# A change to a kernel

A Trainium2 kernel in raw Bass. Each change is traced through the code before it is run; then its result is given, and at the end why.

## The inputs

From the reference program:

~~~python
kernel_name = 'mk_adaln_ffn_d2_seqx_r8_3db213'
~~~

The reference program's inputs, by name, type and shape:

~~~text
x: float32 [128, 32, 256]
itok_B_0_7: int32 [128]
fside_8xS_0: float32 [8, 32]
itok_B_0_6: int32 [128]
L0_cond_weights: float32 [8, 32, 32]
L0_ffn_gate_w: float32 [8, 256]
L0_ffn_w1: float32 [8, 176, 256]
L0_ffn_w2: float32 [8, 256, 176]
L0_ffn_w3: float32 [8, 176, 256]
L0_ffn_sw1: float32 [352, 256]
L0_ffn_sw2: float32 [256, 352]
L0_ffn_sw3: float32 [352, 256]
L1_cond_W: float32 [256, 256]
L1_cond_A: float32 [8, 16, 256]
L1_cond_Bm: float32 [8, 256, 16]
L1_cond_scalings: float32 [8]
L1_ffn_w_gating: float32 [2, 256, 1024]
L1_ffn_w_linear: float32 [1024, 256]
~~~

## The kernel

This version passes the check below. Parts that the changes do not touch are left out, as marked.

~~~python
from contextlib import ExitStack
import numpy as np
import concourse.bass as bass
from concourse import mybir
F32 = mybir.dt.float32
F32R = mybir.dt.float32r
BF16 = mybir.dt.bfloat16
F16 = mybir.dt.float16
F8 = mybir.dt.float8e4
I32 = mybir.dt.int32
ALU = mybir.AluOpType
ACT = mybir.ActivationFunctionType
AX = mybir.AxisListType
P = 128
BATCH, CH, D = 128, 32, 256
TOK = BATCH * CH
TILES = TOK // P
GT = 4
GTOK = GT * P
GROUPS = TILES // GT
BPT = P // CH
E, INNER = 8, 176
# ... lines 23 to 28 stand in the diff
HID = 1024
HC = HID // P
SLOT_TILES = 2 * TILES + E
PAIRS = SLOT_TILES // 2
USED_TILES = 2 * TILES + E - 1
# ... lines 34 to 39 left out
EARLY = GROUPS - 2
ENTRIES = 2 * TILES
# ... lines 42 to 45 left out
TROW = CH + 1
C_ID, C_LOW, C_BLK, _, C_ADAPTER, _, C_DESC, C_EXCL, C_J = 0, 128, 256, 260, 261, 262, 264, 272, 336
C_PACK = C_J + P
C_TOKEN = C_PACK + SLOT_TILES
# ... lines 50 to 56 stand in the diff
def adaln_ffn(nc, front_in, adapters, consts, table, x, gate, sw13, sw2, rw13, rw2, l1w, scal, wgate, wlin, out, kept, slots_out):
    x_t = x.rearrange("(g j p) f -> g p j f", j=GT, p=P)
    out_t = out.rearrange("(g j p) f -> g p j f", j=GT, p=P)
    kept_t = kept.rearrange("(g j p) f -> g p j f", j=GT, p=P)
    slots_out_t = slots_out.rearrange("(t p) f -> p t f", p=P)
    ctx = ExitStack()
    with ctx:
        base = [(nc.sbuf_base + 63) // 64 * 64]
        def at(name, shape, dt, place=None):
            place = base if place is None else place
            size = int(np.prod(shape[1:])) * mybir.dt.size(dt)
            t = nc.alloc_sbuf_tensor_at(name, shape, dt, offset=place[0])
            place[0] += (size + 63) // 64 * 64
            return t
        def sem(name):
            return ctx.enter_context(nc.semaphore(name))
        def psum(name, shape, dt=F32):
            return ctx.enter_context(nc.psum_tensor(name, shape, dt))
        cst = at("cst", [P, C_COLS], F32)
        xres = at("xres", [P, TILES, D], F32)
        prob = at("prob", [P, 2, TILES], F32)
        slot = at("slot", [P, 2, TILES], I32)
        perm = at("perm", [P, SLOT_TILES], I32)
        amask = at("amask", [P, BATCH], F32)
        tword = at("tword", [1, WORDS], I32)
# ... lines 82 to 94 stand in the diff
        assert early[0] <= base[0], (early[0], base[0])
        w13l = at("w13l", [P, E, KC * SHARED], F32R)
        swst = at("swst", [P, KC * 2 * SHARED], F32, [base[0]])
        sw2st = at("sw2st", [P, 3 * D], F32, [base[0] + 8 * KC * SHARED])
# ... lines 99 to 101 left out
        w13raw = at("w13raw", [P, E, KC * SHARED], F32, [after_routed - 8 * 2 * D * E - 4 * KC * SHARED * E])
        w2raw = at("w2raw", [P, E, 2 * D], F32, [after_routed - 4 * 2 * D * E])
        xt_at = base[0]
        xtT = at("xtT", [P, GROUPS - 1, KC, GTOK], F32)
# ... lines 106 to 109 left out
        xtL = at("xtL", [P, GROUPS - 2, KC, GTOK], F32R, [xt_at])
# ... lines 111 to 114 left out
        sw13h = at("sw13h", [P, KC, 2 * SHARED], F32R, top)
        sw13l = at("sw13l", [P, KC, 2 * SHARED], F32R, top)
        sw2h = at("sw2h", [SC, 3, D], F32R, top)
# ... lines 118 to 146 left out
        def xtr_of(g):
            return xtr[:, g] if g < GROUPS - 1 else xtr_last[:, :, :]
        def xT_of(g):
            return xtT[:, g] if g < GROUPS - 1 else xtT_last[:, :, :]
        def x_hi_of(i):
            return xsh[:, i % 2 if i <= EARLY else 0]
# ... lines 153 to 166 left out
        r1 = at("r1", [P, TILES, E], F32, pq)
# ... lines 168 to 172 left out
        s1 = at("s1", [P, TILES], F32, pq)
# ... lines 174 to 213 left out
        assert q[0] <= after_routed
        bank = [psum(f"bank{i}", [P, 512]) for i in range(8)]
        S = {}
        def s(name):
# ... lines 218 to 225 stand in the diff
                     "xr_T xr_hi xr_split up_done silr_ready hr_ready hr_T hr_hi hr_split y_done y_kept "
                     "l1_in l1_hi w_cast l1_ready y_stored "
                     "comb_a comb_done xm_T xm_hi xm_split xa_done xa_m xa_hi xa_split H_done h8_ready "
                     "gate_done up2_done gel_ready ff1_ready act_ready act8_ready down_done ob_ready fin_ready last_ready").split():
            s(name)
        x_first = [sem(f"x_first{h}") for h in range(2)]
        x_in = [sem(f"x_in{g}") for g in range(GROUPS)]
# ... lines 233 to 236 left out
        y_out = [sem(f"y_out{k}") for k in range(2)]
        st_in = [sem(f"st_in{k}") for k in range(2)]
        first_in = [sem(f"first_in{j}") for j in range(GT)]
        yg_in = [sem(f"yg_in{k}") for k in range(2)]
# ... lines 241 to 248 stand in the diff
        def _(sp):
            sp.dma_start(tabr[:, :, :].rearrange("p j e -> p (j e)"), table).then_inc(s("table_in"), 16)
            sp.dma_start(xres[:, 0:2, :], x_t[0][:, 0:2, :]).then_inc(x_first[0], 16)
            def load_x(g):
                sp.dma_start(xres[:, g * GT:(g + 1) * GT, :], x_t[g]).then_inc(x_in[g], 16)
            def load_expert(e):
                for raw, src in ((w13raw, rw13), (w2raw, rw2)):
                    sp.dma_start(raw[:, e, :], src[:, e, :]).then_inc(rw_in[e], 16)
            def keep(g):
                sp.wait_ge(s("xt_ready"), g * GT + GT)
                sp.dma_start(kept_t[g], xtr_of(g)).then_inc(kept_early if g < GROUPS - 2 else kept_late, 16)
            for g in range(1, 4):
                load_x(g)
            keep(0)
            load_x(4)
            sp.dma_start(swst[:, :], sw13).then_inc(s("sw_in"), 16)
            keep(1)
            load_x(5)
            sp.dma_start(sw2st[:, :], sw2).then_inc(s("sw_in"), 16)
            keep(2)
# ... lines 269 to 277 stand in the diff
            sp.wait_ge(s("r_perm"), 1)
            sp.wait_ge(s("u_done"), EARLY * 3)
            sp.wait_ge(s("xs_split"), EARLY + 1)
            sp.dma_start(l1st[:, :, :], l1w).then_inc(s("l1_in"), 16)
# ... lines 282 to 295 left out
            for g in range(GROUPS - 1):
                sp.wait_ge(s("fin_ready"), g * 2 + 2)
                sp.dma_start(out_t[g], fin[:, g % 2]).then_inc(o_out[g % 2], 16)
            for n, (j0, j1, _) in enumerate(LAST):
                sp.wait_ge(s("last_ready"), n + 1)
                sp.dma_start(out_t[GROUPS - 1][:, j0:j1, :], fin[:, 1, j0:j1, :]).then_inc(o_out[1], 16)
            sp.wait_ge(o_out[0], 16 * GROUPS // 2)
            sp.wait_ge(o_out[1], 16 * (GROUPS // 2 - 1 + len(LAST)))
        @block.gpsimd
        def _(pool):
            pool.memset(onesb[:, :], 1.0).then_inc(s("c_prep"), 1)
# ... lines 307 to 312 stand in the diff
                    ins = pool.tensor_tensor(lo[:, e, :], raw[:, e, :], hi[:, e, :].bitcast(F32), ALU.subtract)
                ins.then_inc(s("rw_split_pool"), 1)
            pool.wait_ge(s("r_digits"), 1)
            for c in range(POOL_PLACES):
                t = c % TILES
                if c % 28 == 0:
                    pool.wait_ge(s("u_done"), (c // 28 + 1) * 3)
                pool.tensor_scalar(places[:, c, :], cst[:, C_J:C_J + SLOT_TILES], placef[:, c:c + 1],
                                   cst[:, C_TOKEN + t:C_TOKEN + t + 1], ALU.is_equal, ALU.mult).then_inc(s("r_places"), 1)
            pool.wait_ge(s("r_perm"), 1)
            pool.wait_ge(kept_early, 16 * (GROUPS - 2))
# ... lines 324 to 363 left out
            for g in range(GROUPS):
                if g >= 1:
                    final(g - 1)
                if g + 2 < GROUPS:
                    gather(g + 2)
        @block.scalar
        def _(act):
            act.dma_start(front[:, :], front_in).then_inc(s("front_in"), 16)
            act.dma_start(xres[:, 2:GT, :], x_t[0][:, 2:GT, :]).then_inc(x_first[1], 16)
            act.dma_start(cst[:, 0:C_BLK], consts[:, 0:C_BLK]).then_inc(s("shapes_in"), 16)
            act.dma_start(gatew[:, :, :], gate).then_inc(s("gate_in"), 16)
            act.dma_start(cst[:, C_BLK:C_COLS], consts[:, C_BLK:C_COLS]).then_inc(s("const_in"), 16)
# ... lines 376 to 413 stand in the diff
                act.wait_ge(s("g_done"), i * 3 + c + 1)
                if c >= 2:
                    act.wait_ge(s("h_ready"), i * 3 + c - 1)
                act.activation(sil[0:rows, b, :], bank[b][0:rows, :], ACT.Silu).then_inc(s("sil_ready"), 1)
            def shared_h_hi(i, c, buffers=hidden_s, first=False):
                _, hsf, hsh, _ = buffers
                b, rows = c % 2, SCH[c][1]
# ... lines 421 to 423 left out
                act.activation(hsh[0:rows, c, :], hsf[0:rows, b, :], ACT.Copy).then_inc(s("hh_ready"), 1)
# ... lines 425 to 429 left out
                        token_places(*between[c])
            def routed_weight_hi(i):
                act.wait_ge(rw_in[i], 32)
                act.activation(w13h[:, i, :], w13raw[:, i, :], ACT.Copy)
# ... lines 434 to 439 stand in the diff
            routed_weight_hi(1)
            shared_h_hi(0, 0, first=True)
            act.wait_ge(s("m_sub"), 1)
            act.activation(r2[:, :, :], r1[:, :, :], ACT.Exp).then_inc(s("m_exp"), 1)
            shared_act(0, chunks=(1, 2))
            shared_x_hi(2)
            routed_weight_hi(2)
            act.wait_ge(kept_late, 16 * 2)
            def token_places(c0, c1):
                for c in range(c0, c1):
                    t = c % TILES
                    act.wait_ge(s("r_equal"), c - POOL_PLACES + 1)
                    act.activation(places[:, c, :], places[:, c, :], ACT.Copy, scale=cst[:, C_TOKEN + t:C_TOKEN + t + 1]
                                   ).then_inc(s("r_scaled"), 1)
            shared_act(1)
            shared_x_hi(3)
# ... lines 456 to 467 left out
            def routed_x_hi(i, k):
                act.wait_ge(s("xr_T"), i + 1)
                n = tiles_of(i) * KC * P
                act.activation(xgh[:, k, 0:n], bank[3 - k][:, 0:n], ACT.Copy).then_inc(s("xr_hi"), 1)
# ... lines 472 to 482 left out
            def routed_y(i, k, first=False):
# ... lines 484 to 487 left out
                act.activation(yr[:, k, 0:n], bank[5 + k][:, 0:n], ACT.Copy).then_inc(s("y_kept"), 1)
# ... lines 489 to 496 left out
            def second_hi(q):
                act.wait_ge(s("l1_in"), 16)
                act.activation(l1h[:, q, :], l1st[:, q, :], ACT.Copy).then_inc(s("l1_hi"), 1)
# ... lines 500 to 511 left out
            def x_hi(g, first=False):
# ... lines 513 to 515 left out
                for c in range(KC):
                    act.activation(xmh[:, c, :], bank[4 + c][:, :], ACT.Copy).then_inc(s("xm_hi"), 1)
            def xa_hi(g):
                act.wait_ge(s("xa_m"), g + 1)
                act.activation(xah[:, :], xaf[:, :], ACT.Copy).then_inc(s("xa_hi"), 1)
            def gelu(g, c, first=False):
# ... lines 522 to 527 left out
                act.activation(ff1[:, b, :], bank[2 + b][:, :], ACT.Copy).then_inc(s("ff1_ready"), 1)
            def down_out(g, h, first=False):
# ... lines 530 to 532 left out
                act.activation(ob[:, 2 * h:2 * h + 2, :].rearrange("p a b -> p (a b)"), bank[6 + h][:, :],
                               ACT.Copy).then_inc(s("ob_ready"), 1)
            def last_out():
                g = GROUPS - 1
                act.wait_ge(s("fin_ready"), g * 2)
                for n, (j0, j1, b) in enumerate(LAST):
                    act.wait_ge(s("down_done"), g * 2 + n + 1)
                    act.activation(ob[:, j0:j1, :].rearrange("p a b -> p (a b)"),
                                   bank[b][:, 0:(j1 - j0) * D], ACT.Copy).then_inc(s("ob_ready"), 1)
# ... lines 542 to 555 left out
            for g in range(1, GROUPS - 1):
                ffn(g)
            ffn(GROUPS - 1, last=True)
        @block.vector
        def _(dve):
            links = [0]
            def link(ins):
                links[0] += 1
                ins.then_inc(s("c_link"), 1)
# ... lines 565 to 571 stand in the diff
                link(dve.tensor_tensor(prod[:, 0:t1 - t0], *picks(t0, t1), ALU.mult))
                dve.tensor_reduce(wrow[:, t0:t1, :].rearrange("p t j -> p (t j)"),
                                  prod[:, 0:t1 - t0].rearrange("p t j e -> p (t j) e"), AX.X, ALU.add
# ... lines 575 to 604 stand in the diff
                    dve.tensor_tensor(sw13l[:, k, :], swst[:, k * 2 * SHARED:(k + 1) * 2 * SHARED],
                                      sw13h[:, k, :].bitcast(F32), ALU.subtract).then_inc(s("sw_split"), 1)
                else:
# ... lines 608 to 616 stand in the diff
            dve.tensor_copy(seq[:, :], cst[:, C_J:C_J + P])
            shared_weight_lo(0)
            shared_weight_lo(1)
            dve.wait_ge(s("gate_in"), 32)
            dve.wait_ge(s("ids_in"), 16)
            dve.tensor_scalar(amask[:, :], idi[:, :], cst[:, C_ADAPTER:C_ADAPTER + 1], scl[:, 0:1],
                              ALU.is_equal, ALU.mult)
# ... lines 624 to 630 left out
            def hidden_mul(i, c, buffers=hidden_s):
                sil, hsf, _, _ = buffers
                rows, b = SCH[c][1], c % 2
# ... lines 634 to 637 left out
                dve.tensor_tensor(hsf[0:rows, b, :], sil[0:rows, b, :], bank[2 + b][0:rows, :],
                                  ALU.mult).then_inc(s("h_ready"), 1)
            def hidden_lo(i, c, buffers=hidden_s):
                _, hsf, hsh, hsl = buffers
                rows, b = SCH[c][1], c % 2
                dve.wait_ge(s("hh_ready"), i * 3 + c + 1)
                dve.tensor_tensor(hsl[0:rows, c, :], hsf[0:rows, b, :], hsh[0:rows, c, :].bitcast(F32),
                                  ALU.subtract).then_inc(s("hs_split"), 1)
            def add_shared(i, halves=range(2)):
                for h in halves:
                    dve.wait_ge(s("z_done"), i * 2 + h + 1)
                    rows = xres[:, bass.ds(i * GT + 2 * h, 2), :].rearrange("p a b -> p (a b)")
                    dve.tensor_tensor(rows, rows, bank[6 + h][:, :], ALU.add).then_inc(s("z_added"), 1)
            def routed_weight_lo(i):
                dve.wait_ge(s("rw_hi"), i + 1)
                for raw, hi, lo in ((w13raw, w13h, w13l), (w2raw, w2h, w2l)):
                    ins = dve.tensor_tensor(lo[:, i, :], raw[:, i, :], hi[:, i, :].bitcast(F32), ALU.subtract)
                ins.then_inc(s("rw_split"), 1)
# ... lines 656 to 666 stand in the diff
                link(dve.tensor_tensor(hot, r3[:, :, :], over_e(s1[:, :]), ALU.is_equal))
            dve.wait_ge(s("m_sub"), 1)
            link(dve.scalar_tensor_tensor(r3[:, :, :], r1[:, :, :], 0.0, desc, ALU.is_equal, ALU.mult))
            nearest(oh1[:, :, :])
            link(dve.scalar_tensor_tensor(r3[:, :, :], oh1[:, :, :], MASKED, r1[:, :, :], ALU.mult, ALU.add))
            nearest(r3[:, :, :])
            link(dve.tensor_tensor(r3[:, :, :], r3[:, :, :], desc, ALU.mult))
# ... lines 674 to 677 left out
            link(dve.tensor_tensor(ohb[:, :, :].rearrange("p e t -> p t e"), oh1[:, :, :], oh2[:, :, :], ALU.add))
            dve.wait_ge(s("c_prep"), 3)
            dve.tensor_tensor_scan(upto[:, :, :].rearrange("p e t -> p (e t)"), segm[:, :, :].rearrange("p e t -> p (e t)"),
                                   ohb[:, :, :].rearrange("p e t -> p (e t)"), 0.0, ALU.mult, ALU.add).then_inc(s("r_ob"), 1)
# ... lines 682 to 772 left out
            one_hot_lanes(FIRST_LANES + 18, ENTRIES)
            hidden_lo(4, 2)
            routed_weight_lo(2)
            hidden_mul(5, 0)
# ... lines 777 to 785 stand in the diff
            hidden_lo(5, 1)
            hidden_mul(5, 2)
            routed_weight_lo(6)
            hidden_lo(5, 2)
            routed_weight_lo(7)
            def routed_x_lo(i, k):
                dve.wait_ge(s("xr_hi"), i + 1)
                n = tiles_of(i) * KC * P
                dve.tensor_tensor(xgl[:, k, 0:n], bank[3 - k][:, 0:n], xgh[:, k, 0:n].bitcast(F32),
                                  ALU.subtract).then_inc(s("xr_split"), 1)
            def routed_mul(i):
                for j in range(tiles_of(i)):
                    dve.wait_ge(s("silr_ready"), 2 * i + j + 1)
                    dve.tensor_tensor(hr[:, j, :], silr[:, j, 0:P], bank[j][:, INNER:INNER + P], ALU.mult)
                    dve.tensor_tensor(hr[:, 2, j * LO_AT:j * LO_AT + REST], silr[:, j, P:INNER], bank[j][:, INNER + P:2 * INNER],
                                      ALU.mult).then_inc(s("hr_ready"), 1)
            def routed_h_lo(i):
                dve.wait_ge(s("hr_hi"), 2 * i + 1)
                n = tiles_of(i)
                dve.tensor_tensor(hrl[:, 0:n, :], bank[4][:, 0:n * P].rearrange("p (a b) -> p a b", a=n),
                                  hrh[:, 0:n, 0, :].bitcast(F32), ALU.subtract).then_inc(s("hr_split"), 1)
                dve.wait_ge(s("hr_hi"), 2 * i + 2)
                spare = slice(LO_AT, LO_AT + REST)
                for j, own, other in ((0, slice(0, REST), spare), (1, spare, slice(0, REST)))[0:n]:
                    ins = dve.tensor_tensor(hrh[other, j, 1, :], bank[7][own, 0:P], hrh[own, j, 1, :].bitcast(F32), ALU.subtract)
                ins.then_inc(s("hr_split"), 1)
# ... lines 812 to 844 left out
            def combine_a(g, k, j):
                dve.scalar_tensor_tensor(ga[:, k, j, :], ga[:, k, j, :], prob[:, 0, bass.ds(g * GT + j, 1)],
                                         xres[:, bass.ds(g * GT + j, 1), :].rearrange("p a b -> p (a b)"),
                                         ALU.mult, ALU.add).then_inc(s("comb_a"), 1)
            def combine_b(g, k, j):
                dve.wait_ge(s("comb_a"), g * GT + j + 1)
                dve.scalar_tensor_tensor(xm[:, k, j, :], gb[:, k, j, :], prob[:, 1, bass.ds(g * GT + j, 1)],
                                         ga[:, k, j, :], ALU.mult, ALU.add).then_inc(s("comb_done"), 1)
            def gathered(g, k):
                dve.wait_ge(yg_in[k], g * 64 + 64 * k)
            def x_lo(g):
                for c in range(KC):
                    dve.wait_ge(s("xm_hi"), g * KC + c + 1)
                    dve.tensor_tensor(xml[:, c, :], bank[4 + c][:, :], xmh[:, c, :].bitcast(F32),
                                      ALU.subtract).then_inc(s("xm_split"), 1)
            def xa_mask(g):
                nb = GT * BPT
                dve.wait_ge(s("xa_done"), g + 1)
                dve.tensor_tensor(xaf[:, :].rearrange("p (b c) -> p b c", b=nb), bank[4][:, :].rearrange("p (b c) -> p b c", b=nb),
                                  amask[:, bass.ds(g * nb, nb)].unsqueeze(2).broadcast_to([P, nb, CH]),
                                  ALU.mult).then_inc(s("xa_m"), 1)
            def xa_lo(g):
                dve.wait_ge(s("xa_hi"), g + 1)
                dve.tensor_tensor(xal[:, :], xaf[:, :], xah[:, :].bitcast(F32), ALU.subtract).then_inc(s("xa_split"), 1)
# ... lines 869 to 873 left out
            def gated(g, c, first):
# ... lines 875 to 882 left out
                dve.tensor_tensor(actb[:, c % 4, :], gel[:, b, :], ff1[:, b, :], ALU.mult).then_inc(s("act_ready"), 1)
# ... lines 884 to 934 left out
            for g in range(1, GROUPS - 1):
                ffn(g, g % 2, False, False)
            ffn(GROUPS - 1, 1, False, True)
            dve.wait_ge(o_out[1], 16 * (GROUPS // 2 - 1))
            for n, (j0, j1, _) in enumerate(LAST):
                dve.wait_ge(s("ob_ready"), 2 * GROUPS - 1 + n)
                dve.tensor_tensor(fin[:, 1, j0:j1, :].rearrange("p a b -> p (a b)"),
                                  xm[:, 1, j0:j1, :].rearrange("p a b -> p (a b)"),
                                  ob[:, j0:j1, :].rearrange("p a b -> p (a b)"), ALU.add).then_inc(s("last_ready"), 1)
        @block.tensor
        def _(pe):
            def three(dst, ah, al, bh, bl, first, last):
                pe.matmul(dst, al, bh, start=first, stop=False, skip_group_check=True)
# ... lines 948 to 1000 stand in the diff
                          start=True, stop=False, skip_group_check=True)
                pe.wait_ge(s("c_prep"), 3)
                pe.matmul(bank[4][:, 0:TILES * E], onesb[:, :], upto[:, :, :].rearrange("p e t -> p (e t)"),
                          start=False, stop=False, skip_group_check=True)
                pe.matmul(bank[4][:, TILES * E:TILES * E + E], onesb[:, :], upto[:, :, TILES - 1:TILES].rearrange("p e t -> p (e t)"),
                          start=False, stop=True, skip_group_check=True).then_inc(s("r_rank"), 1)
            def listed(c0, c1):
                for c in range(c0, c1):
# ... lines 1009 to 1014 left out
                    ins = pe.matmul(bank[5][:, 0:SLOT_TILES], lane, places[:, c, :],
                                    start=(c == 0), stop=(c == ENTRIES - 1), skip_group_check=True)
                if c1 == ENTRIES:
                    ins.then_inc(s("r_listed"), 1)
            def shared_up(i, first=False, parts=range(6)):
                if parts[0] == 0:
                    pe.wait_ge(s("xs_split"), i + 1)
                for part in parts:
                    c, factor = part // 2, part % 2
                    r0, rows = SCH[c]
                    if c >= 2 or not first:
                        pe.wait_ge(s("h_ready" if factor else "sil_ready"), i * 3 + (c - 1 if c >= 2 else 0))
                    col = factor * SHARED + r0
                    for k in range(KC):
                        ins = three(bank[2 * factor + c % 2][0:rows, :], sw13h[:, k, col:col + rows],
                                    sw13l[:, k, col:col + rows], x_hi_of(i)[:, k, :], x_lo_of(i)[:, k, :], k == 0, k == KC - 1)
                    ins.then_inc(s("u_done" if factor else "g_done"), 1)
            def shared_down(i, buffers=hidden_s, first=False, chunks=range(3)):
# ... lines 1033 to 1035 left out
                for c in chunks:
                    rows = SCH[c][1]
                    pe.wait_ge(s("hs_split"), i * 3 + c + 1)
                    for j in range(GT):
                        ins = three(bank[6 + j // 2][:, (j % 2) * D:(j % 2 + 1) * D],
                                    hsh[0:rows, c, j * P:(j + 1) * P], hsl[0:rows, c, j * P:(j + 1) * P],
                                    sw2h[0:rows, c, :], sw2l[0:rows, c, :], c == 0 and j % 2 == 0, c == 2)
                        if c == 2 and j % 2 == 1:
# ... lines 1044 to 1053 stand in the diff
            ranks()
            for i in range(1, EARLY - 2):
                shared_up(i, parts=range(2, 6))
                shared_down(i, chunks=range(2))
                shared_up(i + 1, parts=range(2))
                shared_down(i, chunks=[2])
            shared_up(EARLY - 2, parts=range(2, 6))
            shared_down(EARLY - 2, chunks=range(2))
            shared_up(EARLY - 1, parts=[0])
            pe.wait_ge(s("m_sub"), 1)
            listed(0, 24)
            shared_up(EARLY - 1, parts=[1])
# ... lines 1066 to 1069 left out
            def routed_T(i, k, first=False):
# ... lines 1071 to 1073 left out
                for j in range(tiles_of(i)):
                    for c in range(KC):
                        col = (j * KC + c) * P
                        ins = pe.transpose(bank[3 - k][:, col:col + P], xg[:, k, j, c * P:(c + 1) * P], ident)
                ins.then_inc(s("xr_T"), 1)
            def routed_up(i, k, experts, first=False):
# ... lines 1080 to 1082 left out
                for j in range(tiles_of(i)):
                    for c in range(KC):
# ... lines 1085 to 1087 left out
                        ins = three(bank[j][:, 0:SHARED], xgh[:, k, x_at], xgl[:, k, x_at], wh, wl, c == 0, c == KC - 1)
                    ins.then_inc(s("up_done"), 1)
            def routed_hT(i, first=False):
# ... lines 1091 to 1095 left out
                ins = pe.transpose(bank[7][:, 0:P], hr[:, 2, :], ident)
                ins.then_inc(s("hr_T"), 1)
            def routed_down(i, k, experts, first=False):
# ... lines 1099 to 1107 left out
                for j in range(tiles_of(i)):
# ... lines 1109 to 1112 left out
                    ins = pe.matmul(dst, hrh[0:LO_AT + REST, j, 1, :], both, start=False, stop=True, skip_group_check=True)
                ins.then_inc(s("y_done"), 1)
# ... lines 1115 to 1140 left out
            def mid_T(g, k, first=False, tiles=range(GT)):
# ... lines 1142 to 1144 left out
                for j in tiles:
                    if first:
                        pe.wait_ge(s("comb_done"), j + 1)
                    for c in range(KC):
                        ins = pe.transpose(bank[4 + c][:, j * P:(j + 1) * P], xm[:, k, j, c * P:(c + 1) * P], ident)
                if tiles[-1] == GT - 1:
                    ins.then_inc(s("xm_T"), 1)
            def adapters_down(g):
                pe.wait_ge(s("xm_split"), (g + 1) * KC)
                for c in range(KC):
                    ins = three(bank[4][:, :], l1h[:, 2, c * P:(c + 1) * P], l1l[:, 2, c * P:(c + 1) * P],
                                xmh[:, c, :], xml[:, c, :], c == 0, c == KC - 1)
                ins.then_inc(s("xa_done"), 1)
# ... lines 1158 to 1169 left out
            def ffn_up(g, k, c, first):
# ... lines 1171 to 1175 left out
                for half, bk, done in ((0, b, "gate_done"), (1, 2 + b, "up2_done")):
                    for kk in range(KC):
                        ins = pe.matmul(bank[bk][:, :], wg8[:, kk, half, c * P:(c + 1) * P], h8[:, k, kk, :],
                                        start=(kk == 0), stop=(kk == KC - 1))
                    ins.then_inc(s(done), 1)
            def ffn_down(g, half, first, chunks=range(HC)):
                if chunks[0] == 0:
                    if not first:
                        pe.wait_ge(s("ob_ready"), g * 2)
                    elif half == 0:
                        pe.wait_ge(s("z_added"), 2 * GROUPS)
                pe.wait_ge(s("act8_ready"), g * HC + (chunks[-1] + 1 if half == 0 else HC))
                for c in chunks:
                    for j in range(2 * half, 2 * half + 2):
                        ins = pe.matmul(bank[6 + half][:, (j % 2) * D:(j % 2 + 1) * D], act8[:, c, j * P:(j + 1) * P],
                                        wl8[:, c, :], start=(c == 0 and j % 2 == 0), stop=(c == HC - 1),
                                        skip_group_check=True)
                if chunks[-1] == HC - 1:
                    ins.then_inc(s("down_done"), 1)
# ... lines 1195 to 1207 left out
            def last_down():
# ... lines 1209 to 1223 left out
                for c in range(HC):
                    ins = product(c, 3, 5, 0)
                ins.then_inc(s("down_done"), 1)
# ... lines 1227 to 1243 left out
            for g in range(1, GROUPS - 1):
                ffn(g, g % 2)
            ffn(GROUPS - 1, 1, last=True)
def _constants():
    c = np.zeros((P, C_COLS), np.float32)
    p = np.arange(P)
    c[:, C_ID:C_ID + P] = np.eye(P)
    c[:, C_LOW:C_LOW + P] = p[:, None] < p[None, :]
    c[:, C_ADAPTER] = p // 16
# ... lines 1253 to 1259 stand in the diff
    k = a.shape[-2] // parts
    a = a.reshape(*a.shape[:-2], k, parts, a.shape[-1])
    return np.moveaxis(a, -2, 0)
def kernel(x, itok_B_0_7, fside_8xS_0, itok_B_0_6, L0_cond_weights, L0_ffn_gate_w, L0_ffn_w1, L0_ffn_w2, L0_ffn_w3,
# ... lines 1264 to 1267 left out
    f = np.float32
    sw2 = np.zeros((3, P, D), f)
    for c, (r0, rows) in enumerate(SCH):
        sw2[c, :rows] = L0_ffn_sw2.T[r0:r0 + rows]
    table = np.concatenate([L0_cond_weights, fside_8xS_0.reshape(E, CH, 1)], 2)
    rw2 = np.zeros((P, E, 2, D), f)
    rw2[:, :, 0] = L0_ffn_w2.transpose(2, 0, 1)[:P]
    for at in (0, LO_AT):
        rw2[at:at + REST, :, 1] = L0_ffn_w2.transpose(2, 0, 1)[P:]
# ... lines 1277 to 1287 stand in the diff
        "x": x.reshape(TOK, D),
        "gate": _by_partition(L0_ffn_gate_w.T),
        "sw13": _by_partition(np.concatenate([L0_ffn_sw1, L0_ffn_sw3], 0).T).reshape(P, -1),
        "sw2": sw2.transpose(1, 0, 2).reshape(P, -1),
        "rw13": _by_partition(np.concatenate([L0_ffn_w1, L0_ffn_w3], 1).transpose(0, 2, 1)).reshape(P, E, -1),
        "rw2": rw2.reshape(P, E, -1),
        "l1w": l1w,
        "scal": np.repeat(L1_cond_scalings, 16).reshape(P, 1),
        "wgate": _by_partition(L1_ffn_w_gating).transpose(0, 2, 1, 3).reshape(P, -1),
        "wlin": _by_partition(L1_ffn_w_linear).reshape(P, -1),
# ... lines 1298 to 1300 left out
    for name, a in ins.items():
        a = np.ascontiguousarray(a)
# ... lines 1303 to 1310 left out
~~~

## The check

Each version is built for the chip and then run in the instruction-level simulator with its race detector on. The run must end, and the outputs must be finite and agree with the reference within bounds. A version can fail by a data race, a semaphore race, a deadlock, NaN or inf, wrong values, a read of memory that it has not written, or a refusal by the build. The simulator fills memory that was never written with NaN and refuses most reads of bytes that still belong to an earlier tile.

## Change 1, to the kernel above

~~~diff
--- before.py
+++ after.py
@@ -23,6 +23,8 @@
 SHARED = 2 * INNER
 REST = INNER - P
 LO_AT = 64
+COLS = 32
+HALF = GROUPS // 2
 SC = 118
 SCH = [(0, SC), (SC, SC), (2 * SC, SHARED - 2 * SC)]
 KC = D // P
@@ -50,7 +52,6 @@
 C_COLS = C_TOKEN + TILES
 MIDDLE = TOK // 2
 FP8_MAX = 240.0
-COND = ((0, 1), (2, 3))
 LAST = ((0, 2, 6), (2, 3, 7), (3, 4, 5))
 def tiles_of(i):
     return min(2, USED_TILES - 2 * i)
@@ -82,13 +83,17 @@
         early = [base[0]]
         tabr = at("tabr", [P, TROW, E], F32, early)
         hot = at("hot", [P, TILES, E], F32, early)
-        wrow = at("wrow", [P, TILES, TROW], F32, early)
-        prod = at("prod", [P, GT, TROW, E], F32, early)
+        wrow = at("wrow", [P, TILES, CH], F32, early)
+        prod = at("prod", [P, GT, CH, E], F32, early)
         early[0] = base[0] + 4 * KC * SHARED * 4
-        front = at("front", [P, TILES + E + BPT], I32, early)
+        front = at("front", [P, 2 * TILES + E], I32, early)
         xtr_last = at("xtr_last", [P, GT, D], F32, early)
-        bd = at("bd", [P, 2, GT, BPT, CH], F32, early)
+        hot_out = at("hot_out", [P, TILES, E], F32, early)
+        bias_of = at("bias_of", [P, TILES, E], F32, early)
+        bias = at("bias", [P, TILES], F32, early)
         gatew = at("gatew", [P, KC, E], F32, early)
+        gate4 = at("gate4", [P, KC, HALF, COLS], F32, early)
+        lraw = at("lraw", [P, 2, P], F32, early)
         scl = at("scl", [P, 1], F32, early)
         idi = at("idi", [P, BATCH], I32, early)
         w13h = at("w13h", [P, E, KC * SHARED], F32R)
@@ -218,8 +223,8 @@
             if name not in S:
                 S[name] = sem(name)
             return S[name]
-        for name in ("ids_in front_in table_in const_in shapes_in gate_in sw_in hot_ready rows_ready c_link c_prep bd_ready "
-                     "cond_done xt_ready T_done xtT_ready logit_psum "
+        for name in ("ids_in front_in table_in const_in shapes_in gate_in sw_in hot_ready rows_ready c_link c_prep bias_made bias_ready "
+                     "cond_done xt_ready T_done xtT_ready gate_spread raw_done raw_kept logit_psum "
                      "m_sub m_exp r_ob r_rank r_digits r_lanes r_places r_listed r_perm r_expert sw_hi sw_split "
                      "r_equal r_scaled xs_hi xs_split g_done u_done sil_ready h_ready hh_ready hs_split z_done z_added "
                      "rw_hi rw_split rw_split_pool "
@@ -241,8 +246,8 @@
         o_out = [sem(f"o_out{k}") for k in range(2)]
         ident = cst[:, C_ID:C_ID + P]
         def picks(t0, t1):
-            shape = [P, t1 - t0, TROW, E]
-            return (tabr[:, :, :].unsqueeze(1).broadcast_to(shape),
+            shape = [P, t1 - t0, CH, E]
+            return (tabr[:, 0:CH, :].unsqueeze(1).broadcast_to(shape),
                     hot[:, t0:t1, :].unsqueeze(2).broadcast_to(shape))
         block = ctx.enter_context(nc.Block())
         @block.sync
@@ -269,9 +274,13 @@
             load_x(6)
             keep(3)
             load_x(7)
-            for g in range(4, GROUPS):
+            keep(4)
+            keep(5)
+            for g in range(6, GROUPS):
                 keep(g)
-                load_expert(g - 4)
+                load_expert(g - 6)
+            load_expert(2)
+            load_expert(3)
             for e in range(4, E):
                 sp.wait_ge(s("u_done"), e - 3)
                 load_expert(e)
@@ -307,6 +316,26 @@
             pool.memset(segm[:, :, :], 1.0).then_inc(s("c_prep"), 1)
             pool.wait_ge(s("c_prep"), 2)
             pool.memset(segm[:, :, 0:1], 0.0).then_inc(s("c_prep"), 1)
+            pool.wait_ge(s("front_in"), 16)
+            pool.tensor_tensor(hot_out[:, :, :], front[:, TILES:2 * TILES].unsqueeze(2).broadcast_to([P, TILES, E]),
+                               front[:, 2 * TILES:].bitcast(F32).unsqueeze(1).broadcast_to([P, TILES, E]), ALU.is_equal
+                               ).then_inc(s("bias_made"), 1)
+            pool.wait_ge(s("table_in"), 16)
+            pool.wait_ge(s("bias_made"), 1)
+            pool.tensor_tensor(bias_of[:, :, :], hot_out[:, :, :], tabr[:, CH:TROW, :].broadcast_to([P, TILES, E]), ALU.mult
+                               ).then_inc(s("bias_made"), 1)
+            pool.memset(gate4[:, :, :, :], 0.0).then_inc(s("gate_spread"), 1)
+            pool.wait_ge(s("gate_in"), 32)
+            pool.wait_ge(s("gate_spread"), 1)
+            for m in range(HALF):
+                pool.tensor_copy(gate4[:, :, m, m * E:(m + 1) * E], gatew[:, :, :]).then_inc(s("gate_spread"), 1)
+            pool.wait_ge(s("sw_in"), 32)
+            for k in range(KC):
+                pool.tensor_copy(sw13h[:, k, :], swst[:, k * 2 * SHARED:(k + 1) * 2 * SHARED]).then_inc(s("sw_hi"), 1)
+            pool.wait_ge(s("xtT_ready"), 2)
+            pool.tensor_copy(x_hi_of(0).rearrange("p a b -> p (a b)"), xT_of(0)[:, :, :].rearrange("p a b -> p (a b)")
+                             ).then_inc(s("xs_hi"), 1)
+            pool.tensor_copy(sw2h[:, :, :].rearrange("p a b -> p (a b)"), sw2st[0:SC, :]).then_inc(s("sw_hi"), 1)
             for e in range(POOL_WEIGHTS):
                 pool.wait_ge(s("rw_hi"), e + 1)
                 for raw, hi, lo in ((w13raw, w13h, w13l), (w2raw, w2h, w2l)):
@@ -376,38 +405,33 @@
             act.dma_start(scl[:, :], scal).then_inc(s("gate_in"), 16)
             act.dma_start(idi[:, :], adapters.partition_broadcast(P)).then_inc(s("ids_in"), 16)
             def conditioned(i):
-                for j in range(GT):
-                    act.wait_ge(s("cond_done"), i * GT + j // 2 * 2 + 2)
-                    act.activation(xtr_of(i)[:, j, :], bank[COND[i % 2][j // 2]][:, (j % 2) * D:(j % 2 + 1) * D], ACT.Identity,
-                                   bias=wrow[:, i * GT + j, CH:CH + 1]).then_inc(s("xt_ready"), 1)
+                if i == 0:
+                    act.wait_ge(s("bias_ready"), 1)
+                for b in range(BPT):
+                    act.wait_ge(s("cond_done"), i * BPT + b + 1)
+                    act.activation(xtr_of(i)[:, b, :], bank[b][:, 0:D], ACT.Identity,
+                                   bias=bias[:, i * GT + b:i * GT + b + 1]).then_inc(s("xt_ready"), 1)
             def shared_x_hi(i):
                 act.wait_ge(s("xtT_ready"), i * 2 + 2)
+                act.wait_ge(s("xs_hi"), i)
                 if i >= 2:
                     act.wait_ge(s("u_done"), (i - 1 if i <= EARLY else i) * 3)
                 act.activation(x_hi_of(i).rearrange("p a b -> p (a b)"), xT_of(i)[:, :, :].rearrange("p a b -> p (a b)"),
                                ACT.Copy).then_inc(s("xs_hi"), 1)
             def keep_xT(i):
-                for h in range(2):
-                    act.wait_ge(s("T_done"), i * 2 + h + 1)
-                    act.activation(xT_of(i)[:, :, 2 * h * P:(2 * h + 2) * P].rearrange("p c (j q) -> p j c q", j=2),
-                                   bank[6 + h][:, :].rearrange("p (j c q) -> p j c q", j=2, c=KC), ACT.Copy
-                                   ).then_inc(s("xtT_ready"), 1)
+                for c in range(KC):
+                    act.wait_ge(s("T_done"), i * KC + c + 1)
+                    act.activation(xT_of(i)[:, c, :], bank[6 + c][:, :], ACT.Copy).then_inc(s("xtT_ready"), 1)
+            def keep_raw(h):
+                act.wait_ge(s("raw_done"), h + 1)
+                act.activation(lraw[:, h, :], bank[4][:, 0:P], ACT.Copy).then_inc(s("raw_kept"), 1)
             conditioned(0)
-            keep_xT(0)
-            conditioned(1)
-            for g in range(2, 5):
+            for g in range(1, GROUPS):
                 conditioned(g)
+                if g == HALF + 2:
+                    keep_raw(0)
                 keep_xT(g - 1)
-            act.wait_ge(s("sw_in"), 32)
-            for k in range(KC):
-                act.activation(sw13h[:, k, :], swst[:, k * 2 * SHARED:(k + 1) * 2 * SHARED], ACT.Copy).then_inc(s("sw_hi"), 1)
-                conditioned(5 + k)
-                keep_xT(4 + k)
-            act.activation(sw2h[:, :, :].rearrange("p a b -> p (a b)"), sw2st[0:SC, :], ACT.Copy).then_inc(s("sw_hi"), 1)
-            shared_x_hi(0)
-            conditioned(7)
-            keep_xT(6)
-            keep_xT(7)
+            keep_xT(GROUPS - 1)
             shared_x_hi(1)
             def shared_silu(i, c, buffers=hidden_s):
                 sil, b, rows = buffers[0], c % 2, SCH[c][1]
@@ -434,6 +458,7 @@
                 act.activation(w2h[:, i, :], w2raw[:, i, :], ACT.Copy).then_inc(s("rw_hi"), 1)
             act.wait_ge(s("sw_split"), KC + 1)
             act.wait_ge(s("xt_ready"), TILES)
+            keep_raw(1)
             routed_weight_hi(0)
             act.wait_ge(kept_early, 16 * (GROUPS - 2))
             shared_silu(0, 0)
@@ -565,7 +590,7 @@
                 dve.wait_ge(s("c_link"), links[0])
             dve.wait_ge(s("front_in"), 16)
             dve.tensor_tensor(hot[:, :, :], front[:, 0:TILES].unsqueeze(2).broadcast_to([P, TILES, E]),
-                              front[:, TILES:TILES + E].bitcast(F32).unsqueeze(1).broadcast_to([P, TILES, E]), ALU.is_equal
+                              front[:, 2 * TILES:].bitcast(F32).unsqueeze(1).broadcast_to([P, TILES, E]), ALU.is_equal
                               ).then_inc(s("hot_ready"), 1)
             selected = [0]
             def select_rows(t0, t1):
@@ -575,30 +600,20 @@
                                   ).then_inc(s("rows_ready"), 1)
                 selected[0] += 1
                 dve.wait_ge(s("rows_ready"), selected[0])
-            def block_diagonal(t0, t1):
-                i, n = t0 // GT, t1 - t0
-                if i >= 2:
-                    dve.wait_ge(s("cond_done"), (i - 1) * GT)
-                dve.tensor_tensor(
-                    bd[:, i % 2, t0 % GT:t0 % GT + n], wrow[:, t0:t1, 0:CH].unsqueeze(2).broadcast_to([P, n, BPT, CH]),
-                    front[:, TILES + E:TILES + E + BPT].bitcast(F32).unsqueeze(1).unsqueeze(3).broadcast_to([P, n, BPT, CH]), ALU.mult
-                    ).then_inc(s("bd_ready"), 1)
             def shared_x_lo(i):
                 dve.wait_ge(s("xs_hi"), i + 1)
                 if i == EARLY:
                     dve.wait_ge(s("u_done"), EARLY * 3)
                 elif i <= 1:
-                    dve.wait_ge(s("logit_psum"), i + 1)
+                    dve.wait_ge(s("raw_done"), 1)
                 dve.tensor_tensor(x_lo_of(i).rearrange("p a b -> p (a b)"), xT_of(i)[:, :, :].rearrange("p a b -> p (a b)"),
                                   x_hi_of(i).bitcast(F32).rearrange("p a b -> p (a b)"), ALU.subtract).then_inc(s("xs_split"), 1)
             dve.wait_ge(s("table_in"), 16)
             dve.wait_ge(s("hot_ready"), 1)
-            for h in range(2):
-                select_rows(2 * h, 2 * h + 2)
-                block_diagonal(2 * h, 2 * h + 2)
-            for i in range(1, 3):
-                select_rows(i * GT, (i + 1) * GT)
-                block_diagonal(i * GT, (i + 1) * GT)
+            select_rows(0, GT)
+            dve.wait_ge(s("bias_made"), 2)
+            dve.tensor_reduce(bias[:, :], bias_of[:, :, :], AX.X, ALU.add).then_inc(s("bias_ready"), 1)
+            select_rows(GT, 2 * GT)
             def shared_weight_lo(k):
                 dve.wait_ge(s("sw_hi"), k + 1)
                 if k < KC:
@@ -608,9 +623,8 @@
                     dve.tensor_tensor(sw2l[:, :, :].rearrange("p a b -> p (a b)"), sw2st[0:SC, :],
                                       sw2h[:, :, :].bitcast(F32).rearrange("p a b -> p (a b)"), ALU.subtract
                                       ).then_inc(s("sw_split"), 1)
-            for i in range(3, GROUPS):
+            for i in range(2, GROUPS):
                 select_rows(i * GT, (i + 1) * GT)
-                block_diagonal(i * GT, (i + 1) * GT)
             dve.wait_ge(s("shapes_in"), 16)
             dve.wait_ge(s("const_in"), 16)
             dve.tensor_scalar(lowb[:, :], cst[:, C_LOW:C_LOW + P], -1.0, None, ALU.add)
@@ -656,11 +670,18 @@
             def over_e(v):
                 return v.unsqueeze(2).broadcast_to([P, TILES, E])
             desc = cst[:, C_DESC:C_DESC + E].unsqueeze(1).broadcast_to([P, TILES, E])
-            logit = bank[5][:, 0:TILES * E].rearrange("p (t e) -> p t e", t=TILES)
+            def logit(h):
+                return bank[5][:, h * P:(h + 1) * P].rearrange("p (j m e) -> p m j e", j=GT, m=HALF)
+            def half(v, h):
+                return v[:, h * TILES // 2:(h + 1) * TILES // 2]
             hidden_mul(0, 0)
-            dve.wait_ge(s("logit_psum"), GROUPS)
-            link(dve.tensor_reduce(s1[:, :], logit, AX.X, ALU.max))
-            dve.tensor_tensor(r1[:, :, :], logit, over_e(s1[:, :]), ALU.subtract).then_inc(s("m_sub"), 1)
+            dve.wait_ge(s("logit_psum"), 2)
+            for h in range(2):
+                link(dve.tensor_reduce(half(s1, h).rearrange("p (m j) -> p m j", m=HALF), logit(h), AX.X, ALU.max))
+                ins = dve.tensor_tensor(half(r1, h).rearrange("p (m j) e -> p m j e", m=HALF), logit(h),
+                                        half(s1, h).rearrange("p (m j) -> p m j", m=HALF).unsqueeze(3).broadcast_to([P, HALF, GT, E]),
+                                        ALU.subtract)
+            ins.then_inc(s("m_sub"), 1)
             hidden_lo(0, 0)
             def nearest(hot):
                 link(dve.tensor_reduce(s1[:, :], r3[:, :, :], AX.X, ALU.max))
@@ -777,9 +798,9 @@
             add_shared(4, [0])
             hidden_lo(5, 0)
             add_shared(4, [1])
-            routed_weight_lo(3)
             dve.wait_ge(s("r_listed"), 1)
             dve.tensor_scalar(perm[:, :], bank[5][:, 0:SLOT_TILES], float(MIDDLE), None, ALU.add).then_inc(s("r_perm"), 1)
+            routed_weight_lo(3)
             routed_weight_lo(4)
             hidden_mul(5, 1)
             routed_weight_lo(5)
@@ -948,53 +969,56 @@
                 pe.matmul(dst, ah, bl, start=False, stop=False, skip_group_check=True)
                 return pe.matmul(dst, ah, bh, start=False, stop=last, skip_group_check=True)
             def condition(i):
+                pe.wait_ge(s("rows_ready"), i + 1)
+                for sem_in in x_first if i == 0 else [x_in[i]]:
+                    pe.wait_ge(sem_in, 16)
+                for b in range(BPT):
+                    if i >= 1:
+                        pe.wait_ge(s("xt_ready"), (i - 1) * BPT + b + 1)
+                    rows = slice(b * CH, (b + 1) * CH)
+                    for j in range(GT):
+                        ins = pe.matmul(bank[b][j * CH:(j + 1) * CH, 0:D], wrow[rows, i * GT + j, :], xres[rows, i * GT + j, :],
+                                        start=True, stop=True, tile_position=(b * CH, j * CH))
+                    ins.then_inc(s("cond_done"), 1)
+            def transpose_xt(i):
                 if i >= 1:
-                    pe.wait_ge(s("bd_ready"), i + 2)
-                    pe.wait_ge(x_in[i], 16)
-                if i >= 2:
-                    pe.wait_ge(s("xt_ready"), i * GT - GT)
-                for j in range(GT):
-                    if i == 0 and j % 2 == 0:
-                        pe.wait_ge(s("bd_ready"), j // 2 + 1)
-                        pe.wait_ge(x_first[j // 2], 16)
-                    pe.matmul(bank[COND[i % 2][j // 2]][:, (j % 2) * D:(j % 2 + 1) * D], bd[:, i % 2, j].rearrange("p a b -> p (a b)"),
-                              xres[:, bass.ds(i * GT + j, 1), :].rearrange("p a b -> p (a b)"),
-                              start=True, stop=True).then_inc(s("cond_done"), 1)
-            def transpose_xt(i, first=False):
-                for h in range(2):
-                    pe.wait_ge(s("xt_ready"), i * GT + 2 * h + 2)
-                    if not first:
-                        pe.wait_ge(s("xtT_ready"), i * 2)
-                    for j in range(2 * h, 2 * h + 2):
-                        for c in range(KC):
-                            col = ((j - 2 * h) * KC + c) * P
-                            ins = pe.transpose(bank[6 + h][:, col:col + P], xtr_of(i)[:, j, c * P:(c + 1) * P], ident)
-                    ins.then_inc(s("T_done"), 1)
+                    pe.wait_ge(s("xtT_ready"), i * 2)
+                for b in range(BPT):
+                    pe.wait_ge(s("xt_ready"), i * BPT + b + 1)
+                    for c in range(KC):
+                        ins = pe.transpose(bank[6 + c][:, :].rearrange("p (j b r) -> p b j r", j=GT, b=BPT)[:, b],
+                                           xtr_of(i)[:, b, c * P:(c + 1) * P], ident)
+                        if b == BPT - 1:
+                            ins.then_inc(s("T_done"), 1)
             def router(i):
+                h, m = i // HALF, i % HALF
                 pe.wait_ge(s("xtT_ready"), i * 2 + 2)
-                for j in range(GT):
-                    col = (i * GT + j) * E
-                    for c in range(KC):
-                        ins = pe.matmul(bank[5][:, col:col + E], xT_of(i)[:, c, j * P:(j + 1) * P], gatew[:, c, :],
-                                        start=(c == 0), stop=(c == KC - 1), skip_group_check=True)
-                ins.then_inc(s("logit_psum"), 1)
+                if m == 0 and h:
+                    pe.wait_ge(s("raw_kept"), h)
+                for c in range(KC):
+                    for j in range(GT):
+                        ins = pe.matmul(bank[4][j * COLS:(j + 1) * COLS, 0:P], gate4[:, c, m, :],
+                                        xT_of(i)[:, c, j * P:(j + 1) * P], start=(m == 0 and c == 0),
+                                        stop=(m == HALF - 1 and c == KC - 1), tile_position=(0, j * COLS), skip_group_check=True)
+                if m == HALF - 1:
+                    ins.then_inc(s("raw_done"), 1)
+            def logits(h):
+                pe.wait_ge(s("raw_kept"), h + 1)
+                pe.transpose(bank[5][:, h * P:(h + 1) * P], lraw[:, h, :], ident).then_inc(s("logit_psum"), 1)
             pe.wait_ge(s("c_prep"), 1)
             for _ in range(WARM):
                 pe.matmul(bank[3][:, 0:P], onesb[:, :], onesb[:, :], start=True, stop=True)
             condition(0)
             pe.wait_ge(s("shapes_in"), 16)
-            transpose_xt(0, True)
-            condition(1)
-            pe.wait_ge(s("gate_in"), 32)
-            router(0)
-            condition(2)
-            for i in range(1, GROUPS - 1):
+            for i in range(GROUPS - 1):
+                condition(i + 1)
                 transpose_xt(i)
-                if i >= 2:
+                if i == 1:
+                    pe.wait_ge(s("gate_spread"), 1 + HALF)
+                if i >= 1:
                     router(i - 1)
-                if i + 2 < GROUPS:
-                    condition(i + 2)
-            transpose_xt(GROUPS - 1)
+                if i == HALF + 1:
+                    logits(0)
             def ranks():
                 pe.wait_ge(s("r_ob"), 1)
                 pe.matmul(bank[4][:, 0:TILES * E], lowb[:, :], ohb[:, :, :].rearrange("p e t -> p (e t)"),
@@ -1044,10 +1068,13 @@
                             ins.then_inc(s("z_done"), 1)
             pe.wait_ge(s("sw_split"), KC + 1)
             shared_up(0, True, parts=[0])
+            transpose_xt(GROUPS - 1)
             router(GROUPS - 2)
             shared_up(0, True, parts=[1])
             router(GROUPS - 1)
-            shared_up(0, True, parts=range(2, 6))
+            shared_up(0, True, parts=[2])
+            logits(1)
+            shared_up(0, True, parts=range(3, 6))
             shared_down(0, first=True, chunks=range(2))
             shared_up(1, parts=range(2))
             shared_down(0, first=True, chunks=[2])
@@ -1253,7 +1280,8 @@
     c[:, C_DESC:C_DESC + E] = E - np.arange(E)
     c[:, C_EXCL:C_EXCL + E * E] = (np.arange(E)[None, :] < np.arange(E)[:, None]).reshape(1, -1)
     c[:, C_J:C_PACK] = np.arange(P)
-    c[:, C_TOKEN:] = np.arange(TILES)[None, :] * P + p[:, None] - MIDDLE
+    rows = np.arange(TOK).reshape(GROUPS, BPT, GT, CH).transpose(0, 2, 1, 3)
+    c[:, C_TOKEN:] = rows.reshape(TILES, P).T - MIDDLE
     c[:, C_PACK:C_TOKEN] = E ** (np.arange(SLOT_TILES) % 8)
     return c
 def _by_partition(a, parts=P):
@@ -1277,11 +1305,11 @@
     l1w = np.stack([L1_cond_W.T[:P], L1_cond_W.T[P:],
                     np.concatenate([L1_cond_A.reshape(P, D).T[:P], L1_cond_A.reshape(P, D).T[P:]], 1),
                     L1_cond_Bm.transpose(0, 2, 1).reshape(P, D)], 1)
-    shapes = np.zeros((P, E + BPT), f)
-    shapes[:, 0:E] = np.arange(E)
-    shapes[:, E:] = (np.arange(P) // CH)[:, None] == np.arange(BPT)[None]
+    subjects = itok_B_0_7.reshape(GROUPS, GT, BPT)
+    shapes = np.tile(np.arange(E, dtype=f), (P, 1))
     ins = {
-        "front": np.concatenate([np.repeat(itok_B_0_7, CH).reshape(TILES, P).T, shapes.view(np.int32)], 1),
+        "front": np.concatenate([np.repeat(itok_B_0_7, CH).reshape(TILES, P).T,
+                                 np.repeat(subjects.transpose(0, 2, 1), CH).reshape(TILES, P).T, shapes.view(np.int32)], 1),
         "adapters": itok_B_0_6,
         "consts": _constants(),
         "table": np.tile(table.transpose(1, 2, 0).reshape(CH, TROW * E), (BPT, 1)),
~~~

### Trace

1. The diff in order.
   - COLS=32 and HALF=4 are added, and COND goes.
   - The early region loses `bd`, narrows `wrow` and `prod`, and gains `hot_out`, `bias_of`, `bias`, `gate4`, `lraw`.
   - Semaphores `bias_made`, `bias_ready`, `gate_spread`, `raw_done`, `raw_kept` replace `bd_ready`.
   - sync issues experts 0 to 2 later.
   - gpsimd gains the bias products, `gate4`, `sw13h`, `sw2h` and `x_hi_of(0)`.
   - scalar: `conditioned` reads banks 0..3, `keep_xT` reads 6+c, `keep_raw` reads bank 4.
   - vector: the bias reduce, `shared_x_lo` waiting on `raw_done`, logits in two halves, `r_perm` moved ahead of `routed_weight_lo(3)`.
   - tensor: tiled `condition`, strided transposes, `router` into bank 4, `logits` into bank 5, and `transpose_xt(GROUPS - 1)` moved behind the first shared matmuls.
   - host: `C_TOKEN` and `front` are rebuilt.

2. Space. tabr 1088, hot 1024, wrow 4096 and prod 4096 end at 10304, below the jump to 11264. Then front 320, xtr_last 4096, hot_out 1024, bias_of 1024, bias 128, gatew 64, gate4 1024, lraw 1024, scl 64, idi 512 end at 20544. `w13h` is 8*704*4 = 22528, so the assert holds with 1984 bytes spare.

3. Does `w13h` overwrite live early data? Expert 0 covers tabr, hot and the start of wrow. scalar first waits for `sw_split` 3, which follows every `select_rows`, and for `xt_ready` 32, which follows every `cond_done`. The gpsimd read of tabr is behind `bias_made` 2, then `bias_ready`. Expert 6 covers gate4 and lraw. `raw_done` 2 precedes `keep_raw(1)`, and `m_sub` follows `logit_psum` 2. These overlays are ordered.

4. Arithmetic. `condition` puts subject (i, j, b) at partitions j*32.. of bank b. `subjects.transpose(0, 2, 1)` gives the same (i, b, j) order for the bias. The transpose view "(j b r)" restores columns j*128+b*32+r, the natural token order. `kept` rows remain at g*512+b*128+j*32+ch. `C_TOKEN` at tile (g, j), partition (b, ch) gives exactly that number less `MIDDLE`. Router row j*32+m*8+e becomes a bank 5 column, and `logit(h)` reads it as m, j, e. The values agree.

5. PSUM flags and tiles. Different row tiles b write different banks; the four column tiles share a bank on disjoint partitions. The Trainium skill's PSUM page warns about different row tiles in one bank, which does not occur here. In `router`, each quadrant starts once, at m=0 and c=0, so the other groups' bits survive.

6. Does the router handshake hang? At loop trip i=5 the tensor queue runs condition(6), transpose(5), router(4), and the last waits for `raw_kept` 1. scalar at g=6 runs conditioned(6), whose `cond_done` 28 is already issued, then `keep_raw(0)` on `raw_done` 1 from router(3). It proceeds.

7. Shared semaphores. `xs_hi` gets 1 from gpsimd, and scalar waits for `xs_hi` at least i before adding the next. `sw_hi` has a single writer. `gate_spread` reaches 5 = 1 + HALF before the first router. `shared_x_lo(0)` and `(1)` overwrite nothing unread by the router, since `raw_done` 1 follows routers 0 to 3. The `r_perm` move only posts earlier; the read of bank 5 is still behind `r_listed`.

8. Expert loads are later: expert 0 now follows `xt_ready` 28, where it followed 20; experts 1 and 2 follow 32. Their visible guard only becomes stronger.

9. Now the moved transpose. The former tensor order ended the preparation with transpose(7), which waited for `xt_ready` up to 32 before any shared matmul. The new order after loop trip i=6 is condition(7), transpose(6), router(5), then `pe.wait_ge(s("sw_split"), KC + 1)` and `shared_up(0, True, parts=[0])`. Part 0 has c=0 and factor 0, so it writes `bank[2 * factor + c % 2][0:rows, :]` = bank 0, partitions 0..117, all 512 columns.

10. Who has bank 0 at that moment? condition(7) with b=0 wrote `bank[0][..., 0:D]` and posted `cond_done` 29. scalar reads it in conditioned(7), b=0, and posts `xt_ready` 29. Question: does anything make the tensor queue see 29 before part 0? condition(7) itself waits for 25 to 28. transpose(6) waits for `xtT_ready` 12 and `xt_ready` 25 to 28. router(5) waits for `xtT_ready` 12. All of those are met before scalar starts conditioned(7), which comes after `keep_xT(5)`.

11. Could `sw_split` 3 or `xs_split` 1 carry the order? The weight highs now come from gpsimd, on `sw_in` 32. `x_hi_of(0)` comes from gpsimd on `xtT_ready` 2. `shared_x_lo(0)` waits for `xs_hi` 1 and `raw_done` 1. The vector chain printed before them needs rows, constants, ids and gate loads. None depends on `xt_ready` 29. With `first=True` and c=0, `shared_up` skips its `sil_ready` wait. Some vector lines after `amask` are left out, and no printed line supplies the edge.

12. The later parts differ. `parts=[1]` writes bank 2 after transpose(7) has waited for `xt_ready` 32, and part 2 writes bank 1 after the same wait. Only part 0 lies ahead of it. The scalar read and tensor write of bank 0 share bytes and quadrants; the PSUM page also makes such simultaneous access a collision.

13. Could a hang come first? Transpose(7) now stands behind `sw_split` 3 and `xs_split` 1, while `x_lo(1)` needs `keep_xT(7)`. That would hang if left-out vector lines put `x_lo(1)` ahead of the third weight low or of `x_lo(0)`; no printed line shows this.

14. Forecast: values, space and handshakes hold. The fault met first is the unordered pair on bank 0, the scalar read for group 7 against the first shared matmul, because the wait for `xt_ready` 29 moved behind that matmul. A data race is expected.

Verdict before the run: it fails with a data race (chance of passing: 22 in 100).

### Result

The version was refused by the build.

~~~text
AssertionError: tensor_tensor on nc.gpsimd: is_equal with in0 dt.int32, in1 dt.float32 and out dt.float32 has no Pool-engine datapath: with a floating-point out the Pool engine runs only pow, or add, subtract and mult on floating-point inputs (neuron-cc: NCC_IBIR766 "the Pool engine only supports pow/add/subtract/mult for float TensorTensor", or NCC_IXCG966 / NCC_IXCG083 when in0 is a 32- or 64-bit integer); use nc.vector.tensor_tensor
  line 1336, in kernel: adaln_ffn(nc, *args, out, kept, slots_out)
  line 313, in adaln_ffn: @block.gpsimd
  line 320, in _: pool.tensor_tensor(hot_out[:, :, :], front[:, TILES:2 * TILES].unsqueeze(2).broadcast_to([P, TILES, E]),
~~~

## Trying a fix

The message refuses the `hot_out` comparison on `nc.gpsimd`: `is_equal` with `in0` int32 from `front`, `in1` float32 by bitcast, and float32 out. As the message puts it for `tensor_tensor`, with a floating-point out Pool runs only pow, or add, subtract and mult on floating-point inputs. The change added this line; the same operation for `hot` stands on vector.

The comparison has to run on vector and still post `bias_made` 1. Pool waits for that, multiplies float32 operands with an allowed op and posts 2. Casting `front` would leave `is_equal` refused. The other new Pool lines are memsets, copies and that product, so the slip occurs once.

The build stopped before steps 9 to 12 were tested. Their bank 0 fault is separate and holds on the printed lines: part 0 needs `xt_ready` 7*4+1 = 29, so that wait is added before it.

~~~diff
--- before.py
+++ after.py
@@ -317,8 +317,4 @@
             pool.wait_ge(s("c_prep"), 2)
             pool.memset(segm[:, :, 0:1], 0.0).then_inc(s("c_prep"), 1)
-            pool.wait_ge(s("front_in"), 16)
-            pool.tensor_tensor(hot_out[:, :, :], front[:, TILES:2 * TILES].unsqueeze(2).broadcast_to([P, TILES, E]),
-                               front[:, 2 * TILES:].bitcast(F32).unsqueeze(1).broadcast_to([P, TILES, E]), ALU.is_equal
-                               ).then_inc(s("bias_made"), 1)
             pool.wait_ge(s("table_in"), 16)
             pool.wait_ge(s("bias_made"), 1)
@@ -593,4 +589,7 @@
                               front[:, 2 * TILES:].bitcast(F32).unsqueeze(1).broadcast_to([P, TILES, E]), ALU.is_equal
                               ).then_inc(s("hot_ready"), 1)
+            dve.tensor_tensor(hot_out[:, :, :], front[:, TILES:2 * TILES].unsqueeze(2).broadcast_to([P, TILES, E]),
+                              front[:, 2 * TILES:].bitcast(F32).unsqueeze(1).broadcast_to([P, TILES, E]), ALU.is_equal
+                              ).then_inc(s("bias_made"), 1)
             selected = [0]
             def select_rows(t0, t1):
@@ -1068,4 +1067,5 @@
                             ins.then_inc(s("z_done"), 1)
             pe.wait_ge(s("sw_split"), KC + 1)
+            pe.wait_ge(s("xt_ready"), (GROUPS - 1) * BPT + 1)
             shared_up(0, True, parts=[0])
             transpose_xt(GROUPS - 1)
~~~

Vector already compares these dtypes for `hot`, and `bias_made` still goes 1, then 2, with Pool's increment behind its wait for 1. The wait for 29 cannot hang on printed lines: `cond_done` 29 is issued earlier in the tensor queue, and scalar reaches it after `keep_xT(5)`. Space is unchanged. The risk left is a later refusal, such as of the Pool copies into F32R or the strided transposes, or an order hidden in left-out lines. Chance of passing: 73 in 100.

The patched version passed the check.

The pass confirms that the comparison is accepted on vector, and the patch cures the fault for the check. It gives up running this compare on gpsimd beside the `hot` compare; the product stays there. The compare could also stand after `select_rows(0, GT)`, ahead of the wait for `bias_made` 2. No run tested the wait for `xt_ready` 29 alone, so its need rests on the printed waits, and an order in the left-out vector lines after `amask` could supply the same edge. The patched version was not run on a chip.

## Why change 1 failed

What decides the case is the builder's rule, as its message gives it, for one Pool instruction: the operation and all three dtypes are judged together, while the kernel is traced. No semaphore or data order enters into it. Before the change, the `tensor_tensor` printed on gpsimd was a float subtract, and the printed `is_equal` there was a `tensor_scalar`. The one-hot compare stood on vector.

On a chip. The build refuses this version, so no program exists and nothing reaches a chip.

The trace in hindsight. No step checked the added Pool operands for legality. Step 1 folds the instruction into "gpsimd gains the bias products". Step 4 checks only the order of its tiles, and step 3 only its semaphore `bias_made`. The declarations `front` I32 and `hot_out` F32, beside that opcode, show the refused combination to a reader who knows the builder's rule. Step 14 is therefore wrong to name the bank 0 pair as the fault met first and to expect a data race: the build refuses the version before any run.

Step 3 is slightly off: `lraw` spans 18944 to 19968, and expert 6 ends at 19712, so its last 256 bytes lie under expert 7.

The bank 0 race of steps 9 to 12 was not run, since the build stopped first. Its counts hold: before part 0 the tensor queue's printed waits reach only `xt_ready` 28. The patched version waits for 29 there. The race is likely real, behind a fault that is met earlier, but no run had the first fault cured and this wait absent.

To carry over. When a `tensor_tensor` is placed on gpsimd, check its operation together with both input dtypes and the output dtype before tracing any order. By this build's message a floating-point output rules out `is_equal`, and it rules out add, subtract and mult on integer inputs.
